# A change to a kernel

A Trainium2 kernel in raw Bass. Each change is traced through the code before it is run; then its result is given, and at the end why.

## The inputs

The reference program's inputs, by name, type and shape:

~~~text
x: float32 [6250, 64]
src: int32 [206250]
dst: int32 [206250]
edge_attr_16: float32 [206250, 16]
edge_attr_32: float32 [206250, 32]
L0_gnn_W1: float32 [80, 64]
L0_gnn_b1: float32 [64]
L0_gnn_Wres: float32 [64, 64]
L0_gnn_bres: float32 [64]
L1_gnn_Wq0: float32 [64, 64]
L1_gnn_bq0: float32 [64]
L1_gnn_Wk0: float32 [64, 64]
L1_gnn_bk0: float32 [64]
L1_gnn_Wv0: float32 [64, 64]
L1_gnn_bv0: float32 [64]
L1_gnn_We0: float32 [32, 64]
L1_gnn_Ws0: float32 [64, 64]
L1_gnn_bs0: float32 [64]
L1_gnn_Wq1: float32 [64, 64]
L1_gnn_bq1: float32 [64]
L1_gnn_Wk1: float32 [64, 64]
L1_gnn_bk1: float32 [64]
L1_gnn_Wv1: float32 [64, 64]
L1_gnn_bv1: float32 [64]
L1_gnn_We1: float32 [32, 64]
L1_gnn_Ws1: float32 [64, 64]
L1_gnn_bs1: float32 [64]
L1_gnn_Wq2: float32 [64, 64]
L1_gnn_bq2: float32 [64]
L1_gnn_Wk2: float32 [64, 64]
L1_gnn_bk2: float32 [64]
L1_gnn_Wv2: float32 [64, 64]
L1_gnn_bv2: float32 [64]
L1_gnn_We2: float32 [32, 64]
L1_gnn_Ws2: float32 [64, 64]
L1_gnn_bs2: float32 [64]
L1_gnn_prelu_a: float32 []
~~~

## The kernel

This version passes the check below. Parts that the changes do not touch are left out, as marked.

~~~python
import numpy as np
from contextlib import ExitStack
import concourse.bass as bass
from concourse import mybir
F32 = mybir.dt.float32
I32 = mybir.dt.int32
I16 = mybir.dt.int16
BF16 = mybir.dt.bfloat16
ALU = mybir.AluOpType
ACT = mybir.ActivationFunctionType
AX = mybir.AxisListType
BIG = 2.0 ** 99
EPS = 1e-5
T = 8
BE = 128 * T
BIAS = 6
W = 42
# ... lines 18 to 51 left out
def build(nc, z, a, ctx):
    B, NCOL, NT, SM = z.blocks, z.nc, z.tiles, z.smax
# ... lines 54 to 56 left out
    PIECE = [QUADS // 3, QUADS // 3, QUADS - 2 * (QUADS // 3)]
# ... lines 58 to 101 left out
    fl, flf = scratch(1, 2, B, I32), scratch(1, 2, B)
    wi, wf = scratch(1, 2, B, I32), scratch(1, 4, B)
    pe_, n3 = scratch(1, 4, B + 1), scratch(1, 2, SM)
# ... lines 105 to 108 left out
    dwide = Gall[:, 0:B * T].bitcast(I32)
    dnarrow = Gall[:, B * T:B * T + B * T // 2].bitcast(I16)
    srcT = sb("srcT", [128, 4 * KG])
    kb = sb("kb", [128, 128], I16)
    oh = [sb(f"oh{u}", [128, PIECE[2], 128]) for u in range(3)]
# ... lines 114 to 122 left out
    O = [sb(f"O{u}", [128, T, W]) for u in range(3)]
    Ob = [sb(f"Ob{u}", [128, T, W], BF16) for u in range(3)]
# ... lines 125 to 127 left out
    vj = [sb(f"vj{u}", [128, T, 64]) for u in range(3)]
    vals = [sb(f"vals{u}", [128, T, 66]) for u in range(3)]
    al = [sb(f"al{u}", [128, 2 * T]) for u in range(3)]
    tb = [sb(f"tb{u}", [16, 128]) for u in range(3)]
# ... lines 132 to 134 left out
    cont = [sb(f"cont{u}", [128, 1]) for u in range(3)]
# ... lines 136 to 140 left out
    X = sb("X", [W, 2, T + 1])
    Mm = sb("Mm", [W, 2])
    Mb = sb("Mb", [W, 8], BF16)
    d1 = sb("d1", [128, T, 2])
    df = sb("df", [W, 2])
    fb = [sb(f"fb{u}", [W, 66]) for u in range(3)]
    dd = sb("dd", [128, T, 2])
    pEall = pb("pE", [128, 3 * 512])
    pE = [pEall[:, 512 * u:512 * u + 512] for u in range(3)]
# ... lines 150 to 172 left out
    D16 = dram("D16", [B, BE], I16)
# ... lines 174 to 191 left out
    HB = B // 2
# ... lines 193 to 200 left out
    def sync_setup(e):
# ... lines 202 to 219 left out
        e.dma_start(pra[:, :], a["prelu"].rearrange("(a m) -> a m", a=1).to_broadcast([128, 1])).then_inc(s_w, 16)
    def scalar_setup(e):
# ... lines 222 to 224 left out
        e.activation(hT[64:128, :], ident[64:128, 64:65].to_broadcast([64, NCOL]), ACT.Copy).then_inc(su_A, 1)
        e.activation(acc[:, :], ones[0:66, 0:1].to_broadcast([66, NCOL]), ACT.Copy, scale=0.0).then_inc(su_A, 1)
# ... lines 227 to 241 left out
    def vector_setup(e):
# ... lines 243 to 254 left out
        e.tensor_scalar(wi[:, 1, :], wf[:, 0, :], 1.0 / W, None, ALU.mult).then_inc(su_V, 1)
# ... lines 256 to 258 left out
        e.scalar_tensor_tensor(wf[:, 0, :], wf[:, 1, :], -float(W), wf[:, 0, :], ALU.mult, ALU.add).then_inc(su_V, 1)
# ... lines 260 to 267 left out
        e.tensor_tensor(pe_[:, 0, 0:B], wf[:, 1, :], wf[:, 3, :], ALU.add).then_inc(su_V, 1)
        e.wait_ge(su_V, pSV["windows"])
        e.tensor_tensor(pe_[:, 0, 0:B], pe_[:, 0, 0:B], wf[:, 2, :], ALU.subtract).then_inc(su_V, 1)
        e.wait_ge(su_V, pSV["fix"])
        e.tensor_scalar(pe_[:, 0, 0:B], pe_[:, 0, 0:B], 1.0, None, ALU.add).then_inc(su_V, 1)
        e.wait_ge(su_V, pSV["windows1"])
        e.tensor_tensor_scan(pe_[:, 1, 1:B + 1], pe_[:, 3, 0:B], pe_[:, 0, 0:B], 0.0,
                             ALU.mult, ALU.add).then_inc(su_V, 1)
        e.wait_ge(su_V, pSV["scan"])
        e.scalar_tensor_tensor(pe_[:, 2, 0:B], pe_[:, 1, 0:B], -float(W), flf[:, 0, :],
                               ALU.mult, ALU.add).then_inc(su_V, 1)
        e.wait_ge(su_V, pSV["delta"])
        e.tensor_tensor(pe_[:, 0, 0:B - 1], pe_[:, 2, 1:B], pe_[:, 2, 0:B - 1], ALU.subtract).then_inc(su_V, 1)
        e.wait_ge(su_V, pSV["step"])
        e.memset(pe_[:, 0, B - 1:B], 0.0).then_inc(su_V, 1)
# ... lines 283 to 286 left out
        for k in range(2):
            e.tensor_scalar(cmp_[0:HB, k, :], iof[0:HB, :], pcol[0:HB, 0, k:k + 1], None,
                            ALU.is_ge).then_inc(su_V, 1)
            e.tensor_scalar(dlh[0:HB, k, :], ones[0:HB, :], pcol[0:HB, 1, k:k + 1], None,
                            ALU.mult).then_inc(su_V, 1)
        e.wait_ge(su_P, pSP["g1"])
        e.wait_ge(su_V, pSV["f0"])
        e.scalar_tensor_tensor(bf[:, :], iof[:, :], float(W), pG[:, 0:SM], ALU.mult, ALU.add).then_inc(su_V, 1)
        e.wait_ge(su_V, pSV["base"])
        e.tensor_scalar(bf[:, :], bf[:, :], f0[:, 0:1], idle, ALU.add, ALU.min).then_inc(su_V, 1)
        e.tensor_scalar(cmp_[:, 0, :], pS[:, 0:SM], float(B), idle, ALU.is_ge, ALU.mult).then_inc(su_V, 1)
# ... lines 298 to 301 left out
        e.tensor_scalar(tbl[:, :, 0], pS[:, 0:SM], float(B - 1), None, ALU.min).then_inc(su_V, 1)
        e.tensor_scalar(n3[:, 0, :], iof[0:1, :], 3.0, 4.0 + z.peel, ALU.mult, ALU.add).then_inc(su_V, 1)
        e.wait_ge(su_V, pSV["n0"])
        e.tensor_scalar(n3[:, 0, :], n3[:, 0, :], pe_[:, 1, B:B + 1], None, ALU.is_le).then_inc(su_V, 1)
        e.wait_ge(su_V, pSV["n1"])
        e.tensor_reduce(n3[:, 1, 0:1], n3[:, 0, :], AX.X, ALU.add).then_inc(su_V, 1)
# ... lines 308 to 319 left out
        e.tensor_scalar(pmf[:, 1:2], pmf[:, 0:1], float(W), -float(W), ALU.is_ge, ALU.mult).then_inc(su_V, 1)
        e.tensor_scalar(pmf[:, 2:3], pmf[:, 0:1], 2.0 * W, -float(W), ALU.is_ge, ALU.mult).then_inc(su_V, 1)
# ... lines 322 to 325 left out
        e.tensor_scalar(cmp_[:, 1, 0:W + 1], iof[:, 0:W + 1], 3.0, None, ALU.mult).then_inc(su_V, 1)
# ... lines 327 to 329 left out
        e.tensor_reduce(pmf[:, 4:5], cmp_[:, 1, 0:W + 1], AX.X, ALU.add).then_inc(su_V, 1)
# ... lines 331 to 335 left out
        for k, q in enumerate(order_q):
# ... lines 337 to 339 left out
            e.tensor_scalar(pQd[:, k:k + m], iof[:, q:q + m], 128.0, None, ALU.mult).then_inc(su_V, 1)
# ... lines 341 to 346 left out
        for u in range(3):
            e.memset(flg[u][:, :], 0.0).then_inc(su_V, 1)
            e.memset(vals[u][:, :, 64:66], 1.0).then_inc(su_V, 1)
    def tensor_setup(e):
        e.wait_ge(su_V, pSV["step0"])
        e.wait_ge(su_G, pSG["iota"])
        for k in range(2):
            e.matmul(pQ[0:HB, k:k + 1], pe_[:, 1, 1 + k:B + 1:2], ones[0:1, 0:1],
                     start=True, stop=True).then_inc(su_P, 1)
            e.matmul(pQ[0:HB, 2 + k:3 + k], pe_[:, 0, k:B:2], ones[0:1, 0:1],
# ... lines 357 to 366 left out
    key_hi = vj[0][0:KG, :, :].rearrange("p j c -> p (j c)").bitcast(I32)
    key_lo = vj[1][0:KG, :, :].rearrange("p j c -> p (j c)").bitcast(I32)
    key_n = vj[2][0:KG, 0:4, :].rearrange("p j c -> p (j c)").bitcast(I16)
# ... lines 370 to 392 left out
    def node_phase(name, kind, w, H, kv, qt):
# ... lines 394 to 396 left out
        tables = kind != "last"
# ... lines 398 to 419 left out
        col_bank = (pE[2], pY)
        kv_bank = (pE[0], pE[1])
        q_bank = (pQ, pE[0] if kv is None else pE[2])
# ... lines 423 to 453 left out
        pV, pP, pA, pG_ = place(oV), place(oP), place(oA), place(oG)
# ... lines 455 to 486 left out
        def columns_P(e, c):
# ... lines 488 to 491 left out
            if c >= 2:
                e.wait_ge(own["A"], pA["col", c - 2])
# ... lines 494 to 501 left out
        def rows_P(e, c):
            e.wait_ge(own["A"], pA["col", c])
            if c >= 2:
                e.wait_ge(own["A"], pA["ev", c - 2])
# ... lines 506 to 509 left out
        def query_P(e, c):
            e.wait_ge(own["A"], pA["col", c])
            if c >= 2:
                e.wait_ge(own["A"], pA["sk", c - 2])
# ... lines 514 to 542 left out
                             col_bank[c % 2][0:64, 0:128 * tiles_of[c]], func).then_inc(own["A"], 1)
# ... lines 544 to 555 left out
        def query_A(e, c):
# ... lines 557 to 565 left out
            e.wait_ge(own["A"], pA["qf", c])
            e.activation(stq[:, g, 0:m, 0:64], stg[:, g, 0:m, :], ACT.Copy).then_inc(own["A"], 1)
        def sync(e, between=None):
            if kv is not None:
                for c in range(NG):
                    e.wait_ge(own["A"], pA["ev", c])
# ... lines 572 to 599 left out
        def fold_V_ops(e, c):
# ... lines 601 to 610 left out
            e.tensor_tensor(
                val.rearrange("p t (h c) -> p t h c", h=H), pr[:, :, 0:64].rearrange("p t (h c) -> p t h c", h=H),
                den.unsqueeze(3).to_broadcast([128, m, H, 64 // H]), ALU.mult).then_inc(own["V"], 1)
            e.wait_ge(own["V"], pV["avg", c])
            e.tensor_tensor(val, val, skip, ALU.add).then_inc(own["V"], 1)
            e.wait_ge(own["V"], pV["val", c])
            if kind == "mean":
                e.scalar_tensor_tensor(xr, val, 0.0, xr, ALU.max, ALU.add).then_inc(own["V"], 1)
            elif kind == "last":
                e.tensor_tensor(xr, xr, val, ALU.add).then_inc(own["V"], 1)
            else:
                e.tensor_scalar(skip, val, 0.0, pra[:, 0:1], ALU.min, ALU.mult).then_inc(own["V"], 1)
                e.wait_ge(own["V"], pV["neg", c])
                e.scalar_tensor_tensor(val, val, 0.0, skip, ALU.max, ALU.add).then_inc(own["V"], 1)
        def norm_V_ops(e, n, fo):
            ts = slice(4 * fo[0], min(4 * fo[-1] + 4, NT))
            wide = [st[:, k, ts].unsqueeze(2).to_broadcast([128, ts.stop - ts.start, 64]) for k in range(4)]
            if folds:
                e.wait_ge(own["V"], pV[end_V, fo[-1]])
            e.tensor_reduce(st[:, 0, ts], XR[:, ts, :], AX.X, ALU.add).then_inc(own["V"], 1)
            e.wait_ge(own["V"], pV["sum", n])
            e.tensor_scalar(st[:, 0, ts], st[:, 0, ts], 1.0 / 64, None, ALU.mult).then_inc(own["V"], 1)
            e.wait_ge(own["V"], pV["mean", n])
            e.tensor_tensor(WK[:, ts, :], XR[:, ts, :], wide[0], ALU.subtract).then_inc(own["V"], 1)
            e.wait_ge(own["V"], pV["cen", n])
            e.tensor_tensor(SQ[:, ts, :], WK[:, ts, :], WK[:, ts, :], ALU.mult).then_inc(own["V"], 1)
            e.wait_ge(own["V"], pV["sq", n])
            e.tensor_reduce(st[:, 1, ts], SQ[:, ts, :], AX.X, ALU.add).then_inc(own["V"], 1)
            e.wait_ge(own["V"], pV["ssq", n])
            e.tensor_scalar(st[:, 1, ts], st[:, 1, ts], 1.0 / 64, EPS, ALU.mult, ALU.add).then_inc(own["V"], 1)
            e.wait_ge(own["A"], pA["std", n])
            e.reciprocal(st[:, 3, ts], st[:, 2, ts]).then_inc(own["V"], 1)
            e.wait_ge(own["V"], pV["rstd", n])
            e.tensor_tensor(WK[:, ts, :], WK[:, ts, :], wide[3], ALU.mult).then_inc(own["V"], 1)
        def query_V(e, c):
            g, m4 = c % SL, tiles_of[c]
            hi, lo, mi = (stq[:, g, 0:m4, 64 * k:64 * k + 64] for k in range(3))
            rr = rq[:, c % 2, 0:m4, :]
            e.wait_ge(own["A"], pA["hi", c])
            e.tensor_tensor(rr, stg[:, g, 0:m4, :], hi, ALU.subtract).then_inc(own["V"], 1)
            e.wait_ge(own["V"], pV["rr", c])
            e.tensor_copy(mi, rr).then_inc(own["V"], 1)
            e.wait_ge(own["V"], pV["mi", c])
            e.tensor_tensor(lo, rr, mi, ALU.subtract).then_inc(own["V"], 1)
        done = {k: (own[k], len(o)) for k, o in zip("VPAG", (oV, oP, oA, oG))}
        part_end = [pV[end_V, c1 - 1] if folds else 0 for c0, c1 in parts]
        return dict(V=vector, P=tensor, A=scalar, G=pool, S=sync, done=done,
                    kv_tables=list(zip(s_kv, kv_stored)), q_tables=list(zip(s_qt, qt_stored)),
                    parts=[(own["V"], v) for v in part_end])
    spare = sem("spare")
    def edge_pass(name, kind, l, heads, qtab, kvtab, eat):
        H, C = heads, 64 // heads
        scale = 1.0 / float(np.sqrt(np.float32(C)))
        att = kind == "att"
        AR = 64 + H
# ... lines 666 to 675 stand in the diff
                "V": ["C acc", "Z src", "Z O", "Z OT"],
                "P": ["A e", "B agg7", "A q"],
                "A": ["A relu"],
            }
        FULL = "ZABCD" if att else "ZABC"
        DRAIN = ("ABCD", "BCD", "CD", "D") if att else ("ABC", "BC", "C")
        lead = {"Z": 2, "A": 1, "B": 0, "C": -1, "D": -2}
        prog = {k: sem(f"{name}_{k}") for k in "VPA"}
        s_i = [sem(f"{name}_i{u}") for u in range(3)]
        s_e = [sem(f"{name}_e{u}") for u in range(3)]
        s_l = [sem(f"{name}_l{u}") for u in range(3)]
        s_g = [sem(f"{name}_g{u}") for u in range(3)] if att else None
        s_d = None if att else [sem(f"{name}_d{u}") for u in range(3)]
        s_f = sem(f"{name}_first_db") if att else None
        stage = {k: {o[2:]: o[0] for o in order[k]} for k in order}
        pos = {k: {o[2:]: n for n, o in enumerate(order[k])} for k in order}
        K = {k: len(order[k]) for k in order}
        NL = 6 if att else 1
        first_pick = 2 + z.peel
        pick_slot = first_pick % 3
        s_k = sem(f"{name}_k") if att else None
        sel_V = sem(f"{name}_sel") if att else None
        sums = [pSumY, pSumY, pSumY] if att else [pG, pQ, pY]
        columns = pIo if att else ioW[:, :]
        def val(k, o, s):
            t4 = s + (BIAS - lead[stage[k][o]])
            return t4.times(3 * K[k], 0) + (t4.c % 3) * K[k] + pos[k][o] + 1
        def after(e, k, o, s):
            e.wait_ge(prog[k], val(k, o, s))
        def opening(s):
            return isinstance(s.i, int) and s.c <= 1
        def hold(e):
            e.sem_inc(spare, 1)
# ... lines 709 to 726 left out
        def v_O(e, s):
# ... lines 728 to 730 left out
            return e.scalar_tensor_tensor(
                O[u][:, :, :], sdn[u][:, T:2 * T].unsqueeze(2).to_broadcast([128, T, W]),
                bf[:, bass.ds(s.value(), 1)],
                columns.unsqueeze(1).to_broadcast([128, T, W]), ALU.subtract, ALU.is_equal)
# ... lines 735 to 748 left out
        def v_cont(e, s):
            u, before = s.slot, (s - 1).slot
            if isinstance(s.i, int) and s.i == 0 and s.c == 0:
                return e.memset(cont[u][:, :], 0.0)
            return e.tensor_scalar(cont[u][:, :], sdn[before][:, 2 * T - 1:2 * T],
                                   bf[:, bass.ds(s.value(), 1)], None, ALU.is_equal)
        def sel_at(s, k):
            return s.times(5, k + 1 - 5 * (first_pick // 3))
        def v_sel(e, s, inc, n):
            u = s.slot
            to = G[u][:, LAST, :]
            e.tensor_scalar(quarter[:, :], sdn[u][:, LAST:T], 7, 3, ALU.logical_shift_right,
                            ALU.bitwise_and).then_inc(sel_V, 1)
            e.wait_ge(sel_V, sel_at(s, 0))
            e.tensor_tensor(msk[:, :], ioq[:, :], quarter[:, :].to_broadcast([128, 4]),
                            ALU.is_equal).then_inc(sel_V, 1)
            e.wait_ge(sel_V, sel_at(s, 1))
            after(e, "P", "gp", s - 1)
            e.tensor_scalar(to, pPick[:, 0, :], msk[:, 0:1], None, ALU.mult).then_inc(sel_V, 1)
            for k in range(1, 4):
                e.wait_ge(sel_V, sel_at(s, k + 1))
                i = e.scalar_tensor_tensor(to, pPick[:, k, :], msk[:, k:k + 1], to, ALU.mult, ALU.add)
                if k < 3:
                    i.then_inc(sel_V, 1)
            i.then_inc(inc, n)
        def v_oh(e, s):
            k = (s.slot - pick_slot) % 3
            m, f = PIECE[k], FROM[k]
            if k == 0:
                e.wait_ge(s_k, s.times(16, 16 * (2 - first_pick // 3)))
            return e.scalar_tensor_tensor(
                oh[s.slot][:, 0:m, :], kb[:, :].unsqueeze(1).to_broadcast([128, m, 128]), prow[:, 0:1],
                pQd[:, f:f + m].unsqueeze(2).to_broadcast([128, m, 128]), ALU.subtract, ALU.is_equal)
        def v_kj(e, s):
            u = s.slot
# ... lines 784 to 795 stand in the diff
            after(e, "P", "q", s)
            return e.tensor_tensor(kj[:, :, :], kj[:, :, :], pQ[:, :].rearrange("p (j c) -> p j c", c=64), ALU.mult)
        def v_alpha(e, s):
            u = s.slot
            after(e, "V", "prod", s)
            return e.tensor_reduce(al[u][:, 0:H * T].rearrange("p (h j) -> p j h", h=H),
                                   kj[:, :, :].rearrange("p j (h c) -> p j h c", h=H), AX.X, ALU.add)
        def v_flag(e, s):
            u = s.slot
            after(e, "A", "tb", s)
            return e.tensor_tensor(flg[u][0:H * T, 1:128], tb[u][0:H * T, 0:127], tb[u][0:H * T, 1:128],
                                   ALU.subtract)
        def v_scan(e, s):
            u = s.slot
            if opening(s):
                after(e, "V", "flag", s)
            after(e, "P", "aT", s)
            return e.tensor_tensor_scan(Fs[0:H * T, :], flg[u][0:H * T, :], pAT[0:H * T, :], -BIG, ALU.add, ALU.max)
        def masked(e, s, out):
            return e.tensor_tensor(out, pFb[:, 0:H * T].rearrange("p (h j) -> p j h", h=H),
                                   lm[s.slot][:, :].unsqueeze(2).to_broadcast([128, T, H]), ALU.mult)
        def v_fhi(e, s):
            after(e, "P", "Fb", s)
            return masked(e, s, fw[s.slot][:, :, 0:H])
        def v_fm(e, s):
            return masked(e, s, fm[:, :, 0:H])
        def v_flo(e, s):
            u = s.slot
            after(e, "V", "fm", s)
            return e.tensor_tensor(fw[u][:, :, H:2 * H], fm[:, :, 0:H], fw[u][:, :, 0:H], ALU.subtract)
        pmn = pMn[:, 0:(T + 1) * 3 * H].rearrange("p (j h) -> p j h", h=3 * H)
        pme = pMe[:, 0:T * 3 * H].rearrange("p (j h) -> p j h", h=3 * H)
        def v_cr(e, s):
            u = s.slot
            return e.tensor_scalar(cr[:, 0:3 * H], pme[:, T - 1, :], cont[u][:, 0:1], None, ALU.mult)
        def v_X(e, s):
            after(e, "P", "Mn", s)
            return e.tensor_reduce(X[:, 0:H, :], pmn.rearrange("p j (k h) -> p h j k", h=H), AX.X, ALU.add)
        def v_Mhi(e, s):
            after(e, "V", "X", s)
            return e.tensor_reduce(Mb[:, 0:H], X[:, 0:H, :], AX.X, ALU.max)
        def v_Mm(e, s):
            return e.tensor_reduce(Mm[:, 0:H], X[:, 0:H, :], AX.X, ALU.max)
        def v_Mlo(e, s):
            after(e, "V", "Mm", s)
            return e.tensor_tensor(Mb[:, H:2 * H], Mm[:, 0:H], Mb[:, 0:H], ALU.subtract)
        def v_df(e, s):
            return e.tensor_tensor(df[:, 0:H], X[:, 0:H, T], Mm[:, 0:H], ALU.subtract)
        def v_d1(e, s):
            u = s.slot
            return e.tensor_tensor(d1[:, :, 0:H], al[u][:, 0:H * T].rearrange("p (h j) -> p j h", h=H),
                                   pme[:, :, 0:H], ALU.subtract)
# ... lines 848 to 862 stand in the diff
                                  skip_runtime_bounds_check_because=clipped)
        def block_of(e, s):
            return nc.values_load(tbl[0:1, bass.ds(s.value(), 1), 0], [e.engine], min_val=0, max_val=B - 1,
                                  skip_runtime_bounds_check_because=clipped)
        def place_of(e, s):
            _, (b, base) = nc.values_load_multi_w_load_instructions(
                tbl[0:1, bass.ds(s.value(), 1), :], [e.engine], min_val=0, max_val=z.idle,
                skip_runtime_bounds_check_because=clipped)
            return nc.s_assert_within(b, 0, B - 1, skip_runtime_bounds_check_because=clipped), base
        base_of = {}
        def v_facc(e, s, fac=pFac, preset=False):
            if not preset:
                base_of[s.c] = base_at(e, s)
                after(e, "P", "aT", s + 3)
            c = acc[0:AR, bass.ds(base_of[s.c], 1)]
            return e.tensor_scalar(c, c, fac[0:AR, :], None, ALU.mult)
        def v_sum(e, s, out):
            c = acc[0:AR, bass.ds(base_of[s.c], W)]
            return e.tensor_tensor(c, c, out[0:AR, 0:W], ALU.add)
        def v_acc(e, s):
            if att:
                after(e, "V", "facc", s)
            else:
                base_of[s.c] = base_at(e, s)
                after(e, "V", "acc", s - 1)
                after(e, "P", "agg7", s)
            c = acc[0:AR, bass.ds(base_of[s.c], W)]
            return e.tensor_tensor(c, c, sums[s.slot][0:AR, 0:W], ALU.add)
        def p_e0(e, s):
            u = s.slot
            ge16(e, s_e, 1, s)
            if att:
                if isinstance(s.i, int) and s.c == 1:
                    after(e, "V", "vj", s - 1)
                    hold(e)
                return edges(e, u, 0)
            return e.matmul(pE[u][:, :], ea[u][:, 0:128], bd16[:, :], start=True, stop=False)
# ... lines 900 to 908 left out
        def p_OT(e, s, m):
            u = s.slot
            if m == 0:
                after(e, "A", "Ob", s)
                hold(e)
            return e.transpose(pOT[:, 128 * m:128 * m + 128], Ob[u][:, m, :, :].rearrange("p a b -> p (a b)"), idb[:, :])
        def p_q(e, s, j):
# ... lines 916 to 927 left out
            out = pQ if att else pE[u]
# ... lines 929 to 942 left out
        def p_Mn(e, s, j):
            u = s.slot
            if j == 0:
                after(e, "A", "Ob", s)
# ... lines 947 to 949 left out
            lhs = cmb[:, :] if j == T else Ob[u][:, j, :]
            rhs = cr[:, 0:3 * H] if j == T else fw[u][:, j, 0:3 * H]
            return e.matmul(pmn[:, j, :], lhs, rhs, start=False, stop=j == T)
        def p_Me(e, s, j):
            u = s.slot
            if j == 0:
                after(e, "V", "Mlo", s)
# ... lines 957 to 959 left out
        def p_agg(e, s, j, out=None):
# ... lines 961 to 964 left out
            return e.matmul(out[0:AR, 0:W], vals[u][:, j, 0:AR], O[u][:, j, :], start=j == 0, stop=j == T - 1)
        def p_gp(e, s):
            k = (s.slot - pick_slot) % 3
            after(e, "V", "oh", s)
            hold(e)
            if k == 0 and picks(s):
                after(e, "V", "sel", s)
                hold(e)
            for n in range(PIECE[k]):
                q = order_q[FROM[k] + n]
                m = min(4, NT - 4 * q)
                p = e.matmul(pG[:, 0:128 * m], oh[s.slot][:, n, :],
                             KVS[:, 4 * q:4 * q + m, :].rearrange("p t c -> p (t c)"),
                             start=k == 0 and n == 0, stop=k == 2 and n == PIECE[k] - 1)
            return p
        def p_fac(e, s, fac=pFac):
            return e.matmul(fac[0:AR, :], fb[s.slot][:, 0:AR], e0[0:W, :], start=True, stop=True)
        def a_tb(e, s):
            u = s.slot
            rows_for(e, s)
            return e.activation(tb[u][0:H * T, :], dr[u][0:H * T, :], ACT.Identity, scale=BIG)
        def a_lb(e, s):
            u = s.slot
            after(e, "V", "O", s)
            return e.activation(fw[u][:, :, 2 * H:3 * H], lm[u][:, :].unsqueeze(2).to_broadcast([128, T, H]),
                                ACT.Copy, scale=BIG)
        def a_Ob(e, s):
            u = s.slot
            return e.activation(Ob[u][:, :, :], O[u][:, :, :], ACT.Copy)
        def a_fb(e, s):
            after(e, "V", "df", s)
            return e.activation(
                fb[s.slot][:, 0:64].rearrange("p (h c) -> p h c", h=H),
                df[:, 0:H].unsqueeze(2).to_broadcast([W, H, C]), ACT.Exp, scale=scale)
        def a_fbw(e, s):
            return e.activation(fb[s.slot][:, 64:64 + H], df[:, 0:H], ACT.Exp, scale=scale)
# ... lines 1001 to 1008 stand in the diff
            return e.activation(vals[u][:, :, 0:64], pE[u][:, :].rearrange("p (j c) -> p j c", c=64), ACT.Relu)
        dV, dP, dA = (sem(f"{name}_drain_{k}") for k in "VPA") if att else (None, None, None)
        TAIL = z.tail
        HT = -(-TAIL // 4)
        TT = 4 * HT
        nV = place(["sel0", "kj0", "vj0", "flag0", "fhi1", "fm1", "flo1", "cr1", "prod0", "alpha0", "d1_2", "d_2",
                    "X1", "Mhi1", "Mm1", "Mlo1", "df1", "scan0", "vals2", "O0", "cr0", "d1_1", "d_1",
                    "fhi0", "fm0", "flo0", "vals1", "X0", "Mhi0", "Mm0", "Mlo0", "df0", "facc3", "acc3",
                    "d1_0", "d_0", "vals0", "facc2", "acc2", "facc1", "acc1", "facc0", "acc0"])
        nP = place(["Fb1", "q0", "Mn1", "aT0", "agg3", "Me1", "Fb0", "Mn0", "agg2", "Me0", "agg1", "fac0", "agg0"])
        nA = place(["tb0", "lb0", "w2", "fb1", "fbw1", "Ob0", "w1", "fb0", "fbw0", "w0"])
        bank = {3: pG, 2: pE[2], 1: pE[0], 0: pE[1]}
        fac_at = {k: bank[k][0:66, 64:65] for k in (3, 2, 1)}
        def vector_drain(e, n):
            s0 = At(n, 2 + z.peel)
            s1, s2, s3 = s0 - 1, s0 - 2, s0 - 3
            for s in (s3, s2, s1, s0):
                base_of[s.c] = base_at(e, s)
            after(e, "V", "scan", s1)
            full = first_pick // 3
            e.wait_ge(s_g[s0.slot], s0.times(16 * (T - 1), 16 * (min(TAIL, T - 1) + full)))
            if TAIL == T:
                v_sel(e, s0, dV, 1)
                e.wait_ge(dV, nV["sel0"])
            else:
                e.sem_inc(dV, 1)
            e.tensor_tensor(kj[:, 0:TT, :].rearrange("p (h x j) c -> p h x j c", h=HT, x=2),
                            G[s0.slot][:, 0:TT, 0:64].rearrange("p (h x j) c -> p h x j c", h=HT, x=2),
                            pEtiles[s0.slot][:, 0:HT], ALU.add).then_inc(dV, 1)
            e.tensor_tensor(vj[s0.slot][:, 0:TT, :].rearrange("p (h x j) c -> p h x j c", h=HT, x=2),
                            G[s0.slot][:, 0:TT, 64:128].rearrange("p (h x j) c -> p h x j c", h=HT, x=2),
                            pEtiles[s0.slot][:, 0:HT], ALU.add).then_inc(dV, 1)
            e.wait_ge(dA, nA["tb0"])
            flags(e, s0).then_inc(dV, 1)
            e.wait_ge(dP, nP["Fb1"])
            masked(e, s1, fw[s1.slot][:, :, 0:H]).then_inc(dV, 1)
            masked(e, s1, fm[:, :, 0:H]).then_inc(dV, 1)
            e.wait_ge(dV, nV["fm1"])
            split_flo(e, s1).then_inc(dV, 1)
            v_cr(e, s1).then_inc(dV, 1)
            e.wait_ge(dV, nV["kj0"])
            e.wait_ge(dP, nP["q0"])
            e.tensor_tensor(kj[:, 0:TT, :], kj[:, 0:TT, :],
                            pQ[:, 0:64 * TT].rearrange("p (j c) -> p j c", c=64), ALU.mult).then_inc(dV, 1)
            e.wait_ge(dV, nV["prod0"])
            e.tensor_reduce(al[s0.slot][:, 0:H * T].rearrange("p (h j) -> p j h", h=H)[:, 0:TT, :],
                            kj[:, 0:TT, :].rearrange("p j (h c) -> p j h c", h=H), AX.X, ALU.add).then_inc(dV, 1)
            v_d1(e, s2).then_inc(dV, 1)
            e.wait_ge(dV, nV["d1_2"])
            minus(e).then_inc(dV, 1)
            e.wait_ge(dP, nP["Mn1"])
            maxima(e, s1, "1")
            e.wait_ge(dV, nV["flag0"])
            e.wait_ge(dP, nP["aT0"])
            e.tensor_tensor_scan(Fs[0:H * T, :], flg[s0.slot][0:H * T, :], pAT[0:H * T, :], -BIG,
                                 ALU.add, ALU.max).then_inc(dV, 1)
            e.wait_ge(dA, nA["w2"])
            weigh(e, s2).then_inc(dV, 1)
            e.wait_ge(dP, nP["agg3"])
            one_hot(e, s0).then_inc(dV, 1)
            e.wait_ge(dP, nP["Me1"])
            v_cr(e, s0).then_inc(dV, 1)
            v_d1(e, s1).then_inc(dV, 1)
            e.wait_ge(dV, nV["d1_1"])
            minus(e).then_inc(dV, 1)
# ... lines 1074 to 1083 left out
            v_facc(e, s3, fac_at[3], preset=True).then_inc(dV, 1)
            e.wait_ge(dV, nV["facc3"])
            v_sum(e, s3, bank[3]).then_inc(dV, 1)
# ... lines 1087 to 1110 left out
        def weigh_tail(e, s):
            u = s.slot
            return e.tensor_tensor(
                vals[u][:, 0:TT, 0:64].rearrange("p j (h c) -> p j h c", h=H),
                vj[u][:, 0:TT, :].rearrange("p j (h c) -> p j h c", h=H),
                vals[u][:, 0:TT, 64:64 + H].unsqueeze(3).to_broadcast([128, TT, H, C]), ALU.mult)
# ... lines 1117 to 1119 left out
        def minus(e):
            return e.tensor_tensor(dd[:, :, 0:H], d1[:, :, 0:H], pme[:, :, H:2 * H], ALU.subtract)
        def flags(e, s):
            u = s.slot
            return e.tensor_tensor(flg[u][0:H * T, 1:128], tb[u][0:H * T, 0:127], tb[u][0:H * T, 1:128],
                                   ALU.subtract)
        def one_hot(e, s):
            u = s.slot
            return e.scalar_tensor_tensor(
                O[u][:, :, :], sdn[u][:, T:2 * T].unsqueeze(2).to_broadcast([128, T, W]),
                bf[:, bass.ds(s.value(), 1)],
                ioW[:, :].unsqueeze(1).to_broadcast([128, T, W]), ALU.subtract, ALU.is_equal)
        def weigh(e, s):
            u = s.slot
            return e.tensor_tensor(
                vals[u][:, :, 0:64].rearrange("p j (h c) -> p j h c", h=H),
                vj[u][:, :, :].rearrange("p j (h c) -> p j h c", h=H),
                vals[u][:, :, 64:64 + H].unsqueeze(3).to_broadcast([128, T, H, C]), ALU.mult)
        def maxima(e, s, k):
            e.tensor_reduce(X[:, 0:H, :], pmn.rearrange("p j (k h) -> p h j k", h=H), AX.X, ALU.add).then_inc(dV, 1)
            e.wait_ge(dV, nV["X" + k])
            v_Mm_hi(e).then_inc(dV, 1)
            v_Mm(e, s).then_inc(dV, 1)
            e.wait_ge(dV, nV["Mm" + k])
            e.tensor_tensor(Mb[:, H:2 * H], Mm[:, 0:H], Mb[:, 0:H], ALU.subtract).then_inc(dV, 1)
            v_df(e, s).then_inc(dV, 1)
        def v_Mm_hi(e):
            return e.tensor_reduce(Mb[:, 0:H], X[:, 0:H, :], AX.X, ALU.max)
        def tensor_drain(e, n):
            s0 = At(n, 2 + z.peel)
            s1, s2, s3 = s0 - 1, s0 - 2, s0 - 3
            after(e, "V", "scan", s1)
            hold(e)
            e.transpose(pFb[:, 0:H * T], Fs[0:H * T, :], ident[0:H * T, 0:H * T]).then_inc(dP, 1)
            for j in range(TT - 1):
                p_q(e, s0, j)
            p_q(e, s0, TT - 1).then_inc(dP, 1)
# ... lines 1157 to 1162 stand in the diff
            p_Mc(e, s1)
            after(e, "A", "Ob", s1)
            hold(e)
            e.wait_ge(dV, nV["cr1"])
            hold(e)
            maxes(e, s1).then_inc(dP, 1)
            e.wait_ge(dV, nV["alpha0"])
            hold(e)
            e.transpose(pAT[0:H * T, :], al[s0.slot][:, 0:H * T], ident[:, :]).then_inc(dP, 1)
            for j in range(4, T - 1):
                p_agg(e, s3, j, bank[3])
            p_agg(e, s3, T - 1, bank[3]).then_inc(dP, 1)
            e.wait_ge(dV, nV["Mlo1"])
            hold(e)
            spread(e, s1).then_inc(dP, 1)
            e.wait_ge(dV, nV["scan0"])
            hold(e)
            e.transpose(pFb[:, 0:H * T], Fs[0:H * T, :], ident[0:H * T, 0:H * T]).then_inc(dP, 1)
            p_Mc(e, s0)
            e.wait_ge(dV, nV["vals2"])
            hold(e)
            p_fac(e, s2, fac_at[2])
            for j in range(4):
                p_agg(e, s2, j, bank[2])
            e.wait_ge(dA, nA["Ob0"])
            hold(e)
            e.wait_ge(dV, nV["flo0"])
            hold(e)
            maxes(e, s0).then_inc(dP, 1)
            for j in range(4, T - 1):
                p_agg(e, s2, j, bank[2])
            p_agg(e, s2, T - 1, bank[2]).then_inc(dP, 1)
# ... lines 1195 to 1208 left out
            for j in range(TT - 1):
                e.matmul(bank[0][0:AR, 0:W], vals[s0.slot][:, j, 0:AR], O[s0.slot][:, j, :], start=j == 0, stop=False)
            e.matmul(bank[0][0:AR, 0:W], vals[s0.slot][:, TT - 1, 0:AR], O[s0.slot][:, TT - 1, :],
# ... lines 1212 to 1214 left out
        def maxes(e, s):
            u = s.slot
            for j in range(T):
                e.matmul(pmn[:, j, :], Ob[u][:, j, :], fw[u][:, j, 0:3 * H], start=False, stop=False)
# ... lines 1219 to 1224 left out
        def scalar_drain(e, n):
# ... lines 1226 to 1229 left out
            e.activation(fw[s0.slot][:, :, 2 * H:3 * H], lm[s0.slot][:, :].unsqueeze(2).to_broadcast([128, T, H]),
                         ACT.Copy, scale=BIG).then_inc(dA, 1)
# ... lines 1232 to 1247 left out
        def factor(e, s):
            return e.activation(
                fb[s.slot][:, 0:64].rearrange("p (h c) -> p h c", h=H),
                df[:, 0:H].unsqueeze(2).to_broadcast([W, H, C]), ACT.Exp, scale=scale)
        def missing(e, k, t, first, last):
            t4 = t + BIAS
            n, m = pos[k][first], pos[k][last] + 1
            e.wait_ge(prog[k], t4.times(3 * K[k], 0) + t4.c % 3 * K[k] + n)
            e.sem_inc(prog[k], m - n)
        def made(s):
            return not isinstance(s.i, int) or s.c >= first_pick - 3
        def vector_step(e, t, on):
            pV = prog["V"]
            zt, at, bt, ct, dt = t + 2, t + 1, t, t - 1, t - 2
            if not att:
                if "C" in on:
                    v_acc(e, ct).then_inc(pV, 1)
                else:
                    missing(e, "V", t, "acc", "acc")
                if "Z" in on:
# ... lines 1268 to 1270 left out
                else:
                    missing(e, "V", t, "src", "OT")
                return
            if "A" in on:
# ... lines 1275 to 1278 left out
            else:
                missing(e, "V", t, "sel", "vj")
            if "B" in on:
# ... lines 1282 to 1285 left out
            else:
                missing(e, "V", t, "fhi", "cr")
            if "Z" in on:
                v_OT(e, zt).then_inc(pV, 1)
            else:
                missing(e, "V", t, "OT", "OT")
            if "A" in on:
                v_prod(e, at).then_inc(pV, 1)
                v_alpha(e, at).then_inc(pV, 1)
            else:
                missing(e, "V", t, "prod", "alpha")
            if "C" in on:
                if "B" not in on:
                    after(e, "P", "Me", ct)
                v_d1(e, ct).then_inc(pV, 1)
                v_d(e, ct).then_inc(pV, 1)
            else:
                missing(e, "V", t, "d1", "d")
            if "Z" in on:
                v_cont(e, zt).then_inc(pV, 1)
                v_last(e, zt).then_inc(pV, 1)
            else:
                missing(e, "V", t, "cont", "last")
            if "A" in on:
                v_flag(e, at).then_inc(pV, 1)
                v_O(e, at).then_inc(pV, 1)
            else:
                missing(e, "V", t, "flag", "O")
            if made(zt):
                v_oh(e, zt).then_inc(pV, 1)
            else:
                missing(e, "V", t, "oh", "oh")
            if "B" in on:
                v_X(e, bt).then_inc(pV, 1)
                v_Mhi(e, bt).then_inc(pV, 1)
                v_Mm(e, bt).then_inc(pV, 1)
                v_Mlo(e, bt).then_inc(pV, 1)
                if "A" not in on:
                    after(e, "A", "fbw", bt - 1)
# ... lines 1325 to 1334 stand in the diff
                if "C" not in on:
                    after(e, "V", "acc", dt - 1)
                v_facc(e, dt, pFacY).then_inc(pV, 1)
                v_acc(e, dt).then_inc(pV, 1)
            else:
                missing(e, "V", t, "facc", "acc")
            if "A" in on:
                v_scan(e, at).then_inc(pV, 1)
            else:
                missing(e, "V", t, "scan", "scan")
        def tensor_step(e, t, on):
            pP = prog["P"]
            zt, at, bt, dt = t + 2, t + 1, t, t - 2
            if not att:
                if "A" in on:
                    p_e0(e, at).then_inc(pP, 1)
                else:
                    missing(e, "P", t, "e", "e")
                if "B" in on:
                    for j in range(T - 1):
                        p_agg(e, bt, j)
                    p_agg(e, bt, T - 1).then_inc(pP, 1)
                else:
                    missing(e, "P", t, "agg7", "agg7")
                if "A" in on:
                    for j in range(T - 1):
                        p_q(e, at, j)
                    p_q(e, at, T - 1).then_inc(pP, 1)
                else:
                    missing(e, "P", t, "q", "q")
                return
            if "B" in on:
                p_Fb(e, bt).then_inc(pP, 1)
            else:
                missing(e, "P", t, "Fb", "Fb")
            if "A" in on:
                for j in range(T - 1):
                    p_q(e, at, j)
                p_q(e, at, T - 1).then_inc(pP, 1)
            else:
                missing(e, "P", t, "q", "q")
# ... lines 1376 to 1381 stand in the diff
                p_agg(e, dt, T - 1).then_inc(pP, 1)
            else:
                missing(e, "P", t, "agg7", "agg7")
            if "B" in on:
                p_Mc(e, bt)
                for j in range(T):
                    p_Mn(e, bt, j)
                p_Mn(e, bt, T).then_inc(pP, 1)
            else:
                missing(e, "P", t, "Mn", "Mn")
            if "Z" in on:
                p_e0(e, zt)
                p_e1(e, zt).then_inc(pP, 1)
            else:
                missing(e, "P", t, "e", "e")
            if "A" in on:
                p_aT(e, at).then_inc(pP, 1)
            else:
                missing(e, "P", t, "aT", "aT")
            if made(at):
                p_gp(e, at).then_inc(pP, 1)
            else:
                missing(e, "P", t, "gp", "gp")
            if "B" in on:
                for j in range(T - 1):
                    p_Me(e, bt, j)
                p_Me(e, bt, T - 1).then_inc(pP, 1)
            else:
                missing(e, "P", t, "Me", "Me")
        def scalar_step(e, t, on):
            pA = prog["A"]
            at, bt, ct = t + 1, t, t - 1
            if "A" in on:
                a_tb(e, at).then_inc(pA, 1)
            else:
                missing(e, "A", t, "tb", "tb")
# ... lines 1418 to 1426 stand in the diff
            else:
                missing(e, "A", t, "lb", "Ob")
            if "B" in on:
                a_fb(e, bt).then_inc(pA, 1)
                a_fbw(e, bt).then_inc(pA, 1)
            else:
                missing(e, "A", t, "fb", "fbw")
        def scalar_mean(e, begin):
            for s, v in begin:
                e.wait_ge(s, v)
            e.sem_inc(prog["A"], (BIAS - 2) * K["A"])
            n = count_of(e)
            missing(e, "A", At(0, -2), "relu", "relu")
            for c in range(3):
                load_db(e, At(0, c), block_of(e, At(0, c)))
            for c in range(3, 3 + z.peel):
                load_db(e, At(0, c), block_of(e, At(0, c)))
                a_relu(e, At(0, c - 3)).then_inc(prog["A"], 1)
            with e.Fori(0, n) as i:
                for c in range(3 + z.peel, 6 + z.peel):
                    load_db(e, At(i, c), block_of(e, At(i, c)))
                    a_relu(e, At(i, c - 3)).then_inc(prog["A"], 1)
            for c in range(z.peel, 3 + z.peel):
                a_relu(e, At(n, c)).then_inc(prog["A"], 1)
            missing(e, "A", At(n, 2 + z.peel), "relu", "relu")
            missing(e, "A", At(n, 3 + z.peel), "relu", "relu")
            e.wait_ge(prog["A"], val_end("A", n))
            hold(e)
        def count_of(e):
            return e.value_load(ntr[0:1, 0:1], min_val=(B - 3 - z.peel) // 3, max_val=(SM - 3 - z.peel) // 3)
        def val_end(k, n):
            return n * (3 * K[k]) + (BIAS + (5 if att else 4) + z.peel) * K[k]
        def vector(e, begin):
            for s, v in begin:
                e.wait_ge(s, v)
            e.sem_inc(prog["V"], (BIAS - 2) * K["V"])
            n = count_of(e)
            vector_step(e, At(0, -2), "Z")
# ... lines 1465 to 1475 left out
            for c, on in enumerate(DRAIN, 1 + z.peel):
                vector_step(e, At(n, c), on)
            e.wait_ge(prog["V"], val_end("V", n))
            hold(e)
        def tensor(e, begin):
# ... lines 1481 to 1484 left out
            tensor_step(e, At(0, -2), "Z")
# ... lines 1486 to 1496 left out
            for c, on in enumerate(DRAIN, 1 + z.peel):
                tensor_step(e, At(n, c), on)
            e.wait_ge(prog["P"], val_end("P", n))
            hold(e)
        def scalar(e, begin):
            for s, v in begin:
                e.wait_ge(s, v)
            e.sem_inc(prog["A"], (BIAS - 2) * K["A"])
            n = count_of(e)
            scalar_step(e, At(0, -2), "Z")
# ... lines 1507 to 1517 left out
            for c, on in enumerate(DRAIN, 1 + z.peel):
                scalar_step(e, At(n, c), on)
# ... lines 1520 to 1523 left out
        def load_ids(e, s, b=None):
            u = s.slot
            b = block_of(e, s) if b is None else b
            if att and not fresh(s):
                after(e, "V", "O", s - 3)
                hold(e)
            elif not fresh(s):
                after(e, "V", "O", s - 3)
# ... lines 1532 to 1539 left out
        def load_db(e, s, b):
# ... lines 1541 to 1544 left out
            e.dma_start(db[u][:, :], D16[bass.ds(b, 1), :].to_broadcast([128, T * 128])).then_inc(
# ... lines 1546 to 1551 left out
        def load_keys(e, s):
            if not (isinstance(s.i, int) and s.c == first_pick):
                after(e, "V", "oh", s - 4)
                hold(e)
            e.dma_start(kb[:, :], K16[bass.ds(s.value(), 1), :].to_broadcast([128, 128])).then_inc(s_k, 16)
# ... lines 1557 to 1600 left out
        def sync(e, ready):
# ... lines 1602 to 1614 left out
            if att:
                after(e, "V", "oh", At(n, 1 + z.peel))
                hold(e)
                e.dma_start(kb[:, :], K16[0:1, :].to_broadcast([128, 128])).then_inc(s_k, 16)
# ... lines 1619 to 1632 left out
        def gathers(e, s, tiles=T):
# ... lines 1634 to 1636 left out
            for j in range(min(tiles, T - 1) if picks(s) else tiles):
                if isinstance(s.i, int):
                    if j == 0 and not fresh(s):
                        after(e, "V", "vj", s - 3)
# ... lines 1641 to 1659 left out
        return dict(V=vector, P=tensor, A=scalar if att else scalar_mean, S=sync, E=sync_edges, G=pool if att else pool_ids)
# ... lines 1661 to 1664 left out
    for l in range(3):
        H = 2 if l < 2 else 1
# ... lines 1667 to 1669 left out
        else:
            att_end.append(node_phase("end2", "last", 0, H, None, None))
    before = [mean_end, att_end[0], att_end[1]]
# ... lines 1673 to 1716 left out
    def _(e):
# ... lines 1718 to 1722 left out
        e.memset(df[:, :], 0.0).then_inc(fold_V, 1)
        mean_end["V"](e, [(fold_V, 1)], vector_keys)
        for l in range(3):
            e.memset(Mb[:, :], BIG).then_inc(Mb_V, 1)
            att_pass[l]["V"](e, [before[l]["done"]["G"], before[l]["done"]["V"], (Mb_V, l + 1), (bfp_V, 1)])
            e.memset(df[:, :], 0.0).then_inc(fold_V, 1)
# ... lines 1729 to 1738 left out
def layout(x, src, dst, edge_attr_16, edge_attr_32, z):
# ... lines 1740 to 1748 left out
    s3 = s.reshape(z.blocks, T, 128)
# ... lines 1750 to 1752 left out
    out["sdn"] = np.ascontiguousarray(np.concatenate([s3, d3, nx], axis=1).transpose(0, 2, 1))
# ... lines 1754 to 1787 left out
~~~

## The check

Each version is built for the chip and then run in the instruction-level simulator with its race detector on. The run must end, and the outputs must be finite and agree with the reference within bounds. A version can fail by a data race, a semaphore race, a deadlock, NaN or inf, wrong values, a read of memory that it has not written, or a refusal by the build. The simulator fills memory that was never written with NaN and refuses most reads of bytes that still belong to an earlier tile. The race detector takes semaphore waits and drains, with what follows from them, as order. Queue order serves between TensorE's matmuls and transposes, except in the row-tile case below; on another engine it does not order a compute instruction's write after an earlier compute instruction's read, whatever the distance. It also counts as data races, when nothing orders them, two engines on one PSUM bank and 32-partition quadrant, reads included; two matmuls from different row tiles of one tiling mode into one bank and quadrant; and two Pool instructions in which different Q7 cores both read or both write the same 16 partitions, the cores being counted from each operand's start partition. A wait on an engine's compute instruction covers its earlier compute instructions. Most reads of SBUF or PSUM bytes last written under another tensor's name are refused, padding included.

## Change 1, to the kernel above

~~~diff
--- before.py
+++ after.py
@@ -666,10 +666,10 @@
         if att:
             order = {
                 "V": ["A sel", "A kj", "A vj", "B fhi", "B fm", "B flo", "B cr", "Z OT", "A prod", "A alpha", "C d1", "C d",
-                      "Z cont", "Z last", "A flag", "A O", "Z oh", "B X", "B Mhi", "B Mm", "B Mlo", "B df", "C vals",
+                      "Z cont", "Z last", "A flag", "A O", "Z oh", "B X", "B Mhi", "B Mm", "B Mlo", "B df",
                       "D facc", "D acc", "A scan"],
                 "P": ["B Fb", "A q", "D agg7", "B Mn", "Z e", "A aT", "A gp", "B Me"],
-                "A": ["A tb", "C w", "C wide", "A lb", "A Ob", "B fb", "B fbw"],
+                "A": ["A tb", "C w", "C vals", "A lb", "A Ob", "B fb", "B fbw"],
             }
         else:
             order = {
@@ -784,12 +784,12 @@
             rows_landed(e, s)
             if picks(s):
                 after(e, "V", "sel", s)
-            after(e, "V", "vals", s - 3)
             if opening(s):
                 after(e, "P", "e", s)
             return e.tensor_tensor(kj[:, :, :].rearrange("p (h x j) c -> p h x j c", h=2, x=2), G[u][:, :, 0:64].rearrange("p (h x j) c -> p h x j c", h=2, x=2), pEtiles[u], ALU.add)
         def v_vj(e, s):
             u = s.slot
+            after(e, "A", "vals", s - 3)
             return e.tensor_tensor(vj[u][:, :, :].rearrange("p (h x j) c -> p h x j c", h=2, x=2), G[u][:, :, 64:128].rearrange("p (h x j) c -> p h x j c", h=2, x=2), pEtiles[u], ALU.add)
         def v_prod(e, s):
             after(e, "V", "kj", s)
@@ -848,15 +848,6 @@
         def v_d(e, s):
             after(e, "V", "d1", s)
             return e.tensor_tensor(dd[:, :, 0:H], d1[:, :, 0:H], pme[:, :, H:2 * H], ALU.subtract)
-        def weights(s):
-            return pE[(s + 1).slot][:, 0:H * T].rearrange("p (j h) -> p j h", h=H)
-        def v_vals(e, s):
-            u = s.slot
-            after(e, "A", "wide", s)
-            return e.tensor_tensor(
-                vals[u][:, :, 0:64].rearrange("p j (h c) -> p j h c", h=H),
-                vj[u][:, :, :].rearrange("p j (h c) -> p j h c", h=H),
-                weights(s).unsqueeze(3).to_broadcast([128, T, H, C]), ALU.mult)
         clipped = "the setup clips every entry of the table to this range"
         def base_at(e, s):
             return nc.values_load(tbl[0:1, bass.ds(s.value(), 1), 1], [e.engine], min_val=0, max_val=z.idle,
@@ -1001,8 +992,14 @@
         def a_w(e, s):
             u = s.slot
             return e.activation(vals[u][:, :, 64:64 + H], dd[:, :, 0:H], ACT.Exp, scale=scale)
-        def a_wide(e, s):
-            return e.activation(weights(s), dd[:, :, 0:H], ACT.Exp, scale=scale)
+        def a_vals(e, s):
+            u = s.slot
+            after(e, "A", "w", s)
+            for j in range(T):
+                for h in range(H):
+                    i = e.activation(vals[u][:, j, C * h:C * h + C], vj[u][:, j, C * h:C * h + C], ACT.Identity,
+                                     scale=vals[u][:, j, 64 + h:65 + h])
+            return i
         def a_relu(e, s):
             u = s.slot
             after(e, "P", "q", s)
@@ -1157,6 +1154,8 @@
             if TAIL == T:
                 e.wait_ge(dV, nV["sel0"])
                 hold(e)
+            after(e, "A", "vals", s3)
+            hold(e)
             p_fac(e, s3, fac_at[3])
             for j in range(4):
                 p_agg(e, s3, j, bank[3])
@@ -1325,10 +1324,6 @@
                 v_df(e, bt).then_inc(pV, 1)
             else:
                 missing(e, "V", t, "X", "df")
-            if "C" in on:
-                v_vals(e, ct).then_inc(pV, 1)
-            else:
-                missing(e, "V", t, "vals", "vals")
             if "D" in on:
                 if "A" not in on:
                     after(e, "P", "agg7", dt)
@@ -1376,6 +1371,8 @@
             if "D" in on:
                 after(e, "V", "acc", dt - 1)
                 hold(e)
+                after(e, "A", "vals", dt)
+                hold(e)
                 p_fac(e, dt, pFacY)
                 for j in range(T - 1):
                     p_agg(e, dt, j)
@@ -1418,9 +1415,9 @@
             if "C" in on:
                 after(e, "V", "d", ct)
                 a_w(e, ct).then_inc(pA, 1)
-                a_wide(e, ct).then_inc(pA, 1)
-            else:
-                missing(e, "A", t, "w", "wide")
+                a_vals(e, ct).then_inc(pA, 1)
+            else:
+                missing(e, "A", t, "w", "vals")
             if "A" in on:
                 a_lb(e, at).then_inc(pA, 1)
                 a_Ob(e, at).then_inc(pA, 1)
~~~

### Trace

1. Hunks in order.
   - Order lists: V loses "C vals"; A's "C wide" becomes "C vals". K["V"] falls by one, K["A"] stays 7.
   - v_kj loses the wait on V "vals" of s-3. v_vj gains a wait on A "vals" of s-3, before it writes vj[u].
   - weights and v_vals go, so pE[(s+1).slot] is no longer written by ACT or read by Vector for weights.
   - a_wide becomes a_vals: 8·H activations per block, reading vj[u] and vals[u][:, :, 64:64+H], writing vals[u][:, :, 0:64].
   - tensor_drain: a wait on A "vals" of s3 before p_fac.
   - vector_step: the vals branch goes. tensor_step: a wait on A "vals" of dt before p_fac. scalar_step: a_vals follows a_w, with missing "w".."vals".

2. Counting. Do the progress values still add up? `K = {k: len(order[k]) for k in order}` and `pos` are derived from the lists, and every start and end value uses K. On V, the groups X..df, facc..acc and scan remain, with no gap where vals stood. On A, `missing(e, "A", t, "w", "vals")` adds two, and the live branch increments twice (`a_w(...)`, then the last activation of a_vals). The sums agree.

3. Operands of a_vals. Output is vals[u][:, j, C*h:C*h+C], shape [128, C]; input vj is the same shape; scale is `vals[u][:, j, 64 + h:65 + h]`, [128, 1] fp32 in SBUF. The Trainium skill's ScalarE page gives out = func(scale * in + bias) and allows a per-partition pointer scale. It is legal. That scale is written by a_w just before on the same engine; the Vector page reports a stale read in a similar case, a ScalarE accumulator output used as the next op's `scale`. `after(e, "A", "w", s)` waits on a_w's increment, which closes it.

4. Does a_vals see vj written? In step t it handles ct = t-1. vj(t-1) is written by Vector in step t-2. ACT waits `after(e, "V", "d", ct)`, an instruction of Vector step t, and such a wait covers Vector's earlier ones. Ordered.

5. Does a_vals overwrite vals while TensorE still reads the slot's earlier block, t-4? agg of t-4 is issued in P step t-2. Vector's d in step t comes after fhi, which waits on P "Fb" of step t, later on TensorE than that agg. Ordered through d. For a_w against a_vals's scale reads of t-4: d of step t follows vj(t+1), which waits on A vals(t-2), a later A instruction than vals(t-4). Ordered.

6. Loop body, vj rewritten. v_vj(t+1) in step t overwrites vj[(t+1).slot], last read by a_vals(t-2) in A step t-1. `after(e, "A", "vals", s - 3)` names exactly that block. First trip: s = 0 in step -1 asks for A vals(-3), in A step -2, where `missing` supplies the value without needing Vector's vj. No cycle there. Middle trip, s = 5: waits on vals(2), done in A step 3, whose own wait is V d(2) of step 3, earlier than V step 4. No cycle.

7. dd. It is written by d in step t+1 and read by a_w and a_vals's partner a_w in step t. Vector formerly waited on "wide". Now vj(t+2), in step t+1 and before d, waits on A vals(t-1) of A step t. Closed.

8. v_kj lost its wait. kj is no operand of vals, and pE no longer carries weights. Non-opening kj(t+1) needs P e(t+1), issued in P step t-1 before aT; Vector's scan in step t-1 waits on `"P", "aT"` of that step. Closed.

9. TensorE loop. agg(dt) reads vals[dt.slot] in step t; `after(e, "A", "vals", dt)` waits on A step t-1. fb(dt), written in A step t-2, is covered by the same wait.

10. Drain, numbers. Let the last ordinary step be t = p = peel within pass n. The drain has s0 = p+2, s1 = p+1, s2 = p, s3 = p-1. So ct of the last step is s3: a_vals(s3) is in A step p, reading vj[s3.slot]. Slots repeat every three blocks, so s0.slot equals s3.slot.

11. vector_drain writes that same buffer: `e.tensor_tensor(vj[s0.slot][:, 0:TT, :]...`. What stands before it? `after(e, "V", "scan", s1)`, the wait on s_g[s0.slot], and, when TAIL == T, v_sel with `after(e, "P", "gp", s - 1)` and its own dV wait. The drain does not call v_vj, so the new A wait is absent here. Did the old code order it? v_vals(s3) was in Vector step p, before scan(s1) of the same step, so the scan wait covered the read. Now the read is on ACT.

12. Is a_vals(s3) ordered another way? In Vector step p the waits on A are vj(p+1), which names vals(p-2), and flag, which names tb(p+1); tb is the first A instruction of step p, before w and vals. On TensorE in step p, agg waits on A vals(p-2), Mn on A Ob(p), made in A step p-1. gp waits on V oh and sel; aT leads back to Vector. The printed `after(e, "V", "vj", s - 3)` of the gathers leads to Vector too; lines 1641 to 1659 are left out, but nothing printed leads from them to A vals. The first wait on dA, `e.wait_ge(dA, nA["tb0"])`, stands after the vj write. TensorE's new wait on A vals(s3) comes after its q0, and nothing of it precedes vj0 either.

13. So ACT's 8·H small reads of vj[s3.slot], started only after V d(s3), and Vector's write of vj[s0.slot] have no order between them. Both touch tiles 0..TT-1. The finding holds in every att pass.

14. Other drain places. dd: minus(s2) comes after the tb0 wait, and scalar_drain's tb0 follows the loop's a_vals on ACT. TensorE's agg(s3) in the drain has its wait. vals[s0.slot] is written by Vector only near the end.

15. Weighing. The loop is consistently rewired, the operands are legal, and no cycle appears. The single fault is the drain's vj0 write against a_vals(s3), unordered on every schedule. A race detector going by order would be expected to report it whatever the timing; wrong values would come second. An unseen wait in the gathers could hide it, which is the remaining doubt.

Verdict before the run: it fails with a data race (chance of passing: 8 in 100).

### Result

The version failed with a data race.

~~~text
RaceCondition: Single-core race (core 0)
WRITE(vj0) without proper synchronization with prior op READ(vj0) which is Activation instruction #4900, but this WRITE is only synchronized with Activation instructions through #4898.
Prior Instruction I-3788 : ACT Activation wait:S[a0_A]>=R[Activation_tmp_3785] out=[dt.float32@vals0_set:[[528, 128], [1, 32]]] in=[dt.float32@vj0_set:[[512, 128], [1, 32]], 0, dt.float32@vals0_set+64:[[528, 128], [1, 1]], 0] func=ActivationFunctionType.Identity 
Current Instruction I-5914 : DVE TensorTensor out=[dt.float32@vj0_set:[[512, 128], [1, 256]]] in=[dt.float32@Gall_set+64:[[3072, 128], [128, 4], [1, 64]], dt.float32@pE_set:[[1536, 128], [1280, 2], [1, 128]]] op=AluOpType.add  update:S[a0_drain_V]++1
~~~

## Trying a fix

Step 13 found it: Activation #4900 (I-3788), a_vals of s3, reads vj0; DVE I-5914 is the vj write of vector_drain, four tiles, 256 elements. It knows Activation only through #4898. The drain bypasses v_vj, so it needs its own wait on "vals" of s3.

~~~diff
--- before.py
+++ after.py
@@ -1033,4 +1033,5 @@
                             G[s0.slot][:, 0:TT, 0:64].rearrange("p (h x j) c -> p h x j c", h=HT, x=2),
                             pEtiles[s0.slot][:, 0:HT], ALU.add).then_inc(dV, 1)
+            after(e, "A", "vals", s3)
             e.tensor_tensor(vj[s0.slot][:, 0:TT, :].rearrange("p (h x j) c -> p h x j c", h=HT, x=2),
                             G[s0.slot][:, 0:TT, 64:128].rearrange("p (h x j) c -> p h x j c", h=HT, x=2),
~~~

The increment of "vals" belongs to the last activation of a_vals, so the wait covers every read of vj[s3.slot]. That block needs only Vector's d of the last ordinary step, so no cycle arises, and no count changes. The later drain write of vals[s0.slot] is behind agg3. What remains is a left-out line that relied on the removed Vector "vals" wait, or an error in values that the race hid. Chance of passing: 84 in 100.

The patched version passed the check.

The run confirms that one wait clears the race and that nothing hidden behind it fails the check; the patched version was not run on a chip. The patch cures the fault and keeps all of the change. It gives up only the overlap of the drain's vj write with `a_vals` of s3. The wait on `nA["tb0"]` directly after that write already holds the later Vector work behind `a_vals`. No other printed place needs mending.

## Why change 1 failed

The deciding rule is the check's: only waits, drains and what follows from them give order between engines. Before the change `v_vals(s3)` preceded `scan(s1)` on Vector, so `after(e, "V", "scan", s1)` in the drain covered the read of vj.

A chip could be harmed: the Trainium skill's architecture page calls unsynced access by parallel engines a real hazard, and early overwriting would corrupt the weighted values (not run).

The trace in hindsight. The forecast was right. Steps 10 to 13 decided it, and they hold.

The result settles the doubt of step 12 about the unprinted gather lines: they gave no such order. Step 10 rests partly on left-out lines, since the call of `vector_drain` is not printed; `after(e, "V", "scan", s1)` supports its placing of the last ordinary step. In this run TT is 4, so `TAIL == T` did not hold and the `v_sel` path in step 11 played no part. The patched version passed, which agrees with step 15 that the drain's write was the single fault.

To carry over. When the last reader of a rotating buffer moves to another engine, check that each writer that reuses the slot, including hand-written drain code that bypasses the loop's helper, is ordered after the new reader, by a wait on that reader's engine or through a chain of waits over other engines.
